# A change to a kernel

A Trainium2 kernel in raw Bass. Each change is traced through the code before it is run; then its result is given, and at the end why.

## The inputs

The reference program's inputs, by name, type and shape:

~~~text
x: float32 [16, 512, 384]
adj: float32 [16, 512, 512]
L0_gnn_Wq: float32 [384, 384]
L0_gnn_bq: float32 [384]
L0_gnn_Wk: float32 [384, 384]
L0_gnn_bk: float32 [384]
L0_gnn_Wv: float32 [384, 384]
L0_gnn_bv: float32 [384]
L0_gnn_beta: float32 []
L1_gnn_Wq: float32 [384, 384]
L1_gnn_Wk: float32 [384, 384]
L1_gnn_Wv: float32 [384, 384]
L1_gnn_bv: float32 [384]
L1_gnn_Wo: float32 [384, 384]
L1_gnn_bo: float32 [384]
~~~

## The kernel

This version passes the check below.

~~~python
from contextlib import ExitStack
import concourse.bass as bass
from concourse import mybir
F32 = mybir.dt.float32
F32R = mybir.dt.float32r
ACT = mybir.ActivationFunctionType
ALU = mybir.AluOpType
AX = mybir.AxisListType
B, N, D, H = 16, 512, 384, 12
HD = D // H
P = 128
NT = N // P
DT = D // P
HC = P // HD
STEPS = DT
TILES = HC * NT
UNITS = 2 * NT
KS = 3 * HD
RING = 4
TRING = 3
SCORE_UNITS = [range(0, 3), range(3, 6), range(6, 9), range(9, 12), range(12, 15), range(15, 16), (), ()]
HEAD_UNITS = [next(u for u, r in enumerate(SCORE_UNITS) if NT * j + NT - 1 in r) for j in range(HC)]
def per_graph(layer):
    kinds = {"scores": H * NT, "qk": 2 * DT, "hT": DT, "v": NT, "post": NT}
    return {**kinds, "zero": DT, "spread": DT} if layer else kinds
def chunk_ahead(c, n):
    return (c + n) // DT, (c + n) % DT
def extras(c, u, layer):
    d1, a1 = chunk_ahead(c, 1)
    d2, a2 = chunk_ahead(c, 2)
    out = [("scores", d1, a1 * TILES + n) for n in SCORE_UNITS[u]]
    out += [("shift", d1, a1 * HC + j) for j in range(HC) if HEAD_UNITS[j] == u]
    if u < 2:
        out += [("qk", d2, 2 * a2 + u)]
    if u == 3 and layer:
        out += [("zero", d2, a2), ("spread", 0, c)]
    if c == 0:
        out += {3: [("stats", 1, 0)], 4: [("post", -1, 0), ("post", -1, 1)], 5: [("relu", 1, 0), ("post", -1, 2), ("post", -1, 3)],
                7: [("hT", 1, i) for i in range(DT)]}.get(u, [])
    if c == 0 and u >= 4:
        out += [("bias", 1, u - 4)]
    if c > 0 and u in (5, 7):
        out += [("v", 1, 2 * (c - 1) + (u - 5) // 2)]
    return out
def opening(layer):
    zero = [[("zero", 1, a)] if layer else [] for a in range(2)]
    out = [("stats", 1, 0), ("relu", 1, 0)] + [("hT", 1, i) for i in range(DT)]
    out += [("qk", 1, 0), ("qk", 1, 1)] + zero[0] + [("bias", 1, i) for i in range(NT)] + [("v", 1, i) for i in range(NT)]
    out += [("qk", 1, 2), ("qk", 1, 3)] + zero[1]
    for j in range(HC):
        out += [("scores", 1, j * NT + t) for t in range(NT)] + [("shift", 1, j)]
    return out
def closing():
    return [("post", -1, i) for i in range(NT)]
def runs(part, d):
    return not (part == "first" and d < 0 or part == "last" and d > 0)
class Ring:
    def __init__(self, layer):
        kinds = per_graph(layer)
        body = [i for c in range(STEPS) for u in range(UNITS) for i in extras(c, u, layer) if i[0] in kinds]
        self.slot, self.before = {}, {}
        last = [None] * RING
        for part, graph in (("opening", -1), ("first", 0), ("middle", 1), ("middle again", 2), ("last", 3), ("closing", 4)):
            items = {"opening": opening(layer), "closing": closing()}.get(part, body)
            for at, (kind, d, i) in enumerate(x for x in items if x[0] in kinds):
                if not runs(part, d):
                    continue
                s = at % RING
                p = last[s]
                self.slot[part, kind, d, i] = s
                self.before[part, kind, d, i] = None if p is None else (p[0], p[1] - graph, p[2])
                last[s] = (kind, graph + d, i)
        for (part, *item), s in self.slot.items():
            if part == "middle again":
                assert self.slot["middle", *item] == s
                assert self.before["middle", *item] == self.before[part, *item]
def layer_program(nc, layer, x_in, adj, wq, wk, wv, wo, bq, bk, bv, bo, beta, x_out, mem):
    scale = float(HD) ** -0.5 if layer == 0 else float(D) ** -0.5
    masked = -(2.0 ** 56)
    ring = Ring(layer)
    kinds = per_graph(layer)
    m = mem
    with ExitStack() as ctx:
        def sem(name):
            return ctx.enter_context(nc.semaphore(f"{name}_{layer}"))
        weights_in, x_loaded, adj_loaded = sem("weights_in"), sem("x_loaded"), sem("adj_loaded")
        res_loaded, stacked, x_stored = sem("res_loaded"), sem("stacked"), sem("x_stored")
        const_set, ident_cleared, beta_done = sem("const_set"), sem("ident_cleared"), sem("beta_done")
        ready = {k: sem(f"{k}_ready") for k in kinds}
        probT_ready, pv_done = sem("probT_ready"), sem("pv_done")
        done = {k: sem(f"{k}_done") for k in kinds}
        shift_step, shift_done, exp_done = sem("shift_step"), sem("shift_done"), sem("exp_done")
        den_done, recip_done = sem("den_done"), sem("recip_done")
        probT_act, probT_dve, hi_done, ksum_done, o_done = (
            sem("probT_act"), sem("probT_dve"), sem("hi_done"), sem("ksum_done"), sem("o_done"))
        stats_done, mv_done, rstd_step, h_done = sem("stats_done"), sem("mv_done"), sem("rstd_step"), sem("h_done")
        mask_done, bias_done, biassum_done = sem("mask_done"), sem("bias_done"), sem("biassum_done")
        res_done = sem("res_done")
        block = ctx.enter_context(nc.Block())
        STACK_DMAS = 6 * HC
        WEIGHTS = 6 if layer else 7
        def nth(kind, b, i):
            return kinds[kind] * b + i + 1
        def bodies(eng, body):
            body("first", 0, 0)
            with eng.Fori(0, (B - 2) // 2) as pair:
                body("middle", pair * 2 + 1, 1)
                body("middle", pair * 2 + 2, 0)
            body("last", B - 1, (B - 1) % 2)
        def slab(par, a, d=0):
            return (par + d + a) % 2
        @block.sync
        def _(sp):
            for dst, src in ((m.wq, wq), (m.wk, wk), (m.wv, wv)) + (((m.wo, wo),) if layer else ()):
                sp.dma_start(dst[:], src.rearrange("(t p) n -> p t n", p=P)).then_inc(weights_in, 16)
            for dst, src in [(m.bvb, bv)] + ([(m.bob, bo)] if layer else []):
                sp.dma_start(dst[:], src.rearrange("(a n) -> a n", a=1).to_broadcast([P, D])).then_inc(weights_in, 16)
            if layer == 0:
                sp.dma_start(m.bq[:], bq).then_inc(weights_in, 16)
                sp.dma_start(m.bk[:], bk).then_inc(weights_in, 16)
                sp.dma_start(m.beta[:], beta.rearrange("(a n) -> a n", a=1).to_broadcast([P, 1])).then_inc(weights_in, 16)
            def load_graph(b, par):
                sp.dma_start(m.xin[:], x_in[b].rearrange("(t p) n -> p t n", p=P)).then_inc(x_loaded, 16)
                sp.dma_start(m.bias[par][:], adj[b].rearrange("(t p) n -> p t n", p=P)).then_inc(adj_loaded, 16)
            def load_residual(b):
                sp.dma_start(m.res[:], x_in[b].rearrange("(t p) n -> p t n", p=P)).then_inc(res_loaded, 16)
            def stack(b, a, to, half):
                sp.wait_ge(done["qk"], nth("qk", b, 2 * a + half))
                dst = (m.qst, m.kst)[half][to]
                for j in range(HC):
                    for g, src in enumerate(((m.qhi, m.qhi, m.qlo), (m.khi, m.klo, m.khi))[half]):
                        sp.dma_start(dst[HD * g:HD * (g + 1), j, :].bitcast(F32),
                                     src[HD * j:HD * (j + 1), :].bitcast(F32)).then_inc(stacked, 16)
            def store(b):
                if layer:
                    sp.wait_ge(done["post"], nth("post", b, NT - 1))
                else:
                    sp.wait_ge(res_done, NT * (b + 1) + 2)
                sp.dma_start(x_out[b].rearrange("(t p) n -> p t n", p=P), m.res[:]).then_inc(x_stored, 16)
            def body(part, b, par):
                for c in range(STEPS):
                    if c == 0 and runs(part, 1):
                        load_graph(b + 1, 1 - par)
                    for u in range(UNITS):
                        for kind, d, i in extras(c, u, layer):
                            if kind == "qk" and runs(part, d):
                                stack(b + d, i // 2, slab(par, i // 2, d), i % 2)
                    if c == 0 and part != "first":
                        store(b - 1)
                    if c == 0:
                        if part != "first":
                            sp.wait_ge(x_stored, 16 * b)
                        load_residual(b)
            load_graph(0, 0)
            for kind, d, i in opening(layer):
                if kind == "qk":
                    stack(0, i // 2, i // 2 % 2, i % 2)
            bodies(sp, body)
            store(B - 1)
            sp.wait_ge(x_stored, 16 * B)
        @block.tensor
        def _(pe):
            def item(part, kind, d, i, b, par):
                g = b + d
                to = m.ring[:, ring.slot[part, kind, d, i], :]
                before = ring.before[part, kind, d, i]
                if before is not None:
                    k0, d0, i0 = before
                    pe.wait_ge(done[k0], nth(k0, b + d0, i0))
                if kind == "hT":
                    pe.wait_ge(h_done, NT * (g + 1))
                    for t in range(NT):
                        last = nc.tensor.transpose(to[:, P * t:P * (t + 1)], m.xin[:, t, P * i:P * (i + 1)], m.ident[:])
                if kind == "qk":
                    pe.wait_ge(done["hT"], nth("hT", g, DT - 1))
                    w, a = (m.wq, m.wk)[i % 2], i // 2
                    for t in range(DT):
                        last = nc.tensor.matmul(to, w[:, t, P * a:P * (a + 1)], m.hT[:, t, :], start=t == 0, stop=t == DT - 1)
                if kind == "v":
                    for t in range(DT):
                        last = nc.tensor.matmul(to[:, 0:D], m.hT[:, t, P * i:P * (i + 1)], m.wv[:, t, :], start=t == 0, stop=t == DT - 1)
                if kind == "scores":
                    a, j, t = i // TILES, i // NT % HC, i % NT
                    if i % TILES == 0:
                        pe.wait_ge(stacked, 16 * STACK_DMAS * (DT * g + a + 1))
                    at = slab(par, a, d)
                    last = nc.tensor.matmul(to, m.qst[at][0:KS, j, P * t:P * (t + 1)], m.kst[at][0:KS, j, :], start=True, stop=True)
                if kind == "zero":
                    pe.wait_ge(ksum_done, DT * g + i + 1)
                    for t in range(NT):
                        last = nc.tensor.matmul(to[:, HC * t:HC * (t + 1)], m.qhi[:, P * t:P * (t + 1)], m.ksum[:], start=True, stop=True)
                if kind == "spread":
                    pe.wait_ge(recip_done, DT * g + i + 1)
                    for t in range(NT):
                        for j in range(HC):
                            last = nc.tensor.matmul(to[HD * j:HD * (j + 1), P * t:P * (t + 1)],
                                                    m.recip[par][:, t, HC * i + j:HC * i + j + 1].to_broadcast([P, HD]),
                                                    m.ident[:], start=True, stop=True)
                if kind == "post":
                    if i == 0:
                        pe.wait_ge(o_done, DT * (g + 1))
                    for t in range(DT):
                        o = m.oT[:, t, P * i:P * (i + 1)]
                        if layer:
                            last = nc.tensor.matmul(to[:, 0:D], o, m.wo[:, t, :], start=t == 0, stop=t == DT - 1)
                        else:
                            last = nc.tensor.transpose(to[:, P * t:P * (t + 1)], o, m.ident[:])
                last.then_inc(ready[kind], 1)
            def pv(s, first, par, c, kt):
                pe.wait_ge(probT_act, UNITS * s + 2 * kt + 2)
                pe.wait_ge(probT_dve, UNITS * s + 2 * kt + 2)
                if kt == 0 and not first:
                    pe.wait_ge(o_done, s)
                for j in range(HC):
                    last = nc.tensor.matmul(m.psO[HD * j:HD * (j + 1), :], m.v[par][:, kt, P * c + HD * j:P * c + HD * (j + 1)],
                                            m.probT[:, kt % 2, j, :], start=kt == 0, stop=kt == NT - 1)
                last.then_inc(pv_done, 1)
            def body(part, b, par):
                for c in range(STEPS):
                    s = DT * b + c
                    opens = part == "first" and c == 0
                    if c == 0:
                        pe.wait_ge(done["v"], nth("v", b, NT - 1))
                    for u in range(UNITS):
                        kt, pair = u // 2, u % 2
                        for kind, d, i in extras(c, u, layer):
                            if kind == "scores" and runs(part, d):
                                item(part, kind, d, i, b, par)
                        for n in range(2):
                            j, use = 2 * pair + n, 2 * u + n
                            if kt == 0:
                                pe.wait_ge(exp_done, TILES * s + NT * (j + 1))
                            if not (opens and use < TRING):
                                pe.wait_ge((probT_dve, probT_act)[n], UNITS * s + u - 1 + n)
                            for t in range(NT):
                                last = nc.tensor.transpose(m.psT[:, (2 * UNITS * c + use) % TRING, P * t:P * (t + 1)],
                                                           m.prob[slab(par, c)][:, j, t, P * kt:P * (kt + 1)], m.ident[:])
                            last.then_inc(probT_ready, 1)
                        if u == 0 and not opens:
                            pv(s - 1, part == "first" and c == 1, par if c else 1 - par, (c - 1) % DT, NT - 1)
                        for kind, d, i in extras(c, u, layer):
                            if kind in kinds and kind != "scores" and runs(part, d):
                                item(part, kind, d, i, b, par)
                        if u in (2, 4, 6):
                            pv(s, opens, par, c, u // 2 - 1)
            pe.wait_ge(const_set, m.consts)
            pe.wait_ge(weights_in, 16 * WEIGHTS)
            for kind, d, i in opening(layer):
                if kind in kinds:
                    item("opening", kind, d, i, -1, 1)
            bodies(pe, body)
            pv(DT * B - 1, False, (B - 1) % 2, DT - 1, NT - 1)
            for kind, d, i in closing():
                item("closing", kind, d, i, B, B % 2)
        @block.vector
        def _(dve):
            def carry(u):
                nc.vector.memset(m.tick[:, u:u + 1], 0.0)
            def item(part, kind, d, i, b, par):
                g = b + d
                if kind in kinds:
                    frm = m.ring[:, ring.slot[part, kind, d, i], :]
                if kind == "scores":
                    a, j, t = i // TILES, i // NT % HC, i % NT
                    nc.vector.tensor_tensor_reduce(out=m.prob[slab(par, a, d)][:, j, t, :], in0=frm, in1=m.bias[(par + d) % 2][:, t, :],
                                                   scale=1.0, scalar=-3.0e38, op0=ALU.add, op1=ALU.max,
                                                   accum_out=m.max[:, t, j:j + 1]).then_inc(done["scores"], 1)
                if kind == "shift":
                    a, j = i // HC, i % HC
                    q = DT * g + a
                    dve.wait_ge(done["scores"], nth("scores", g, NT * i + NT - 1))
                    top, shift = m.max[:, :, j], m.shift[:, :, j]
                    if not (part == "opening"):
                        dve.wait_ge(exp_done, TILES * (q - 1) + NT * (j + 1))
                    if layer == 0:
                        nc.vector.tensor_scalar(shift, top, -scale, None, ALU.mult).then_inc(shift_done, 1)
                    else:
                        n = 2 * (HC * q + j)
                        nc.vector.tensor_scalar(m.topzero[:], top, 0.0, 1.0e30, ALU.is_equal, ALU.mult).then_inc(shift_step, 1)
                        dve.wait_ge(shift_step, n + 1)
                        nc.vector.scalar_tensor_tensor(out=m.mark[:], in0=m.rowsum[slab(par, a, d)][:, :, j], scalar=0.0, in1=m.topzero[:],
                                                       op0=ALU.is_equal, op1=ALU.mult).then_inc(shift_step, 1)
                        dve.wait_ge(shift_step, n + 2)
                        nc.vector.scalar_tensor_tensor(out=shift, in0=top, scalar=-scale, in1=m.mark[:],
                                                       op0=ALU.mult, op1=ALU.subtract).then_inc(shift_done, 1)
                if kind == "zero":
                    dve.wait_ge(ready["zero"], nth("zero", g, i))
                    if i == 0:
                        dve.wait_ge(biassum_done, g + 1)
                    nc.vector.tensor_tensor(m.rowsum[slab(par, i, d)][:], frm[:, 0:TILES].rearrange("p (t j) -> p t j", t=NT),
                                            m.biassum[(par + d) % 2][:].to_broadcast([P, NT, HC]), ALU.add).then_inc(done["zero"], 1)
                if kind == "qk":
                    a = i // 2
                    dve.wait_ge(hi_done, nth("qk", g, i))
                    hi, lo = ((m.qhi, m.qlo), (m.khi, m.klo))[i % 2]
                    b1 = (m.bq, m.bk)[i % 2][:, a:a + 1] if layer == 0 else 0.0
                    if layer and i % 2:
                        nc.vector.tensor_scalar(m.ksum[:], m.headmask[:], m.ksum1[:], None, ALU.mult).then_inc(ksum_done, 1)
                    nc.vector.scalar_tensor_tensor(out=lo[:], in0=frm, scalar=b1, in1=hi[:].bitcast(F32),
                                                   op0=ALU.add, op1=ALU.subtract).then_inc(done["qk"], 1)
                if kind == "v":
                    dve.wait_ge(ready["v"], nth("v", g, i))
                    nc.vector.tensor_tensor(m.v[(par + d) % 2][:, i, :], frm[:, 0:D], m.bvb[:], ALU.add).then_inc(done["v"], 1)
                if kind == "stats":
                    dve.wait_ge(x_loaded, 16 * (g + 1))
                    for t in range(NT):
                        nc.vector.bn_stats(m.stats[:, t, :], m.xin[:, t, :]).then_inc(stats_done, 1)
                    if part != "opening":
                        dve.wait_ge(h_done, NT * g)
                    dve.wait_ge(stats_done, NT * (g + 1))
                    carry(UNITS)
                    for t in range(NT):
                        nc.vector.bn_aggr(m.mv[:, t, :], m.stats[:, t, :]).then_inc(mv_done, 1)
                if kind == "bias":
                    bias = m.bias[(par + d) % 2][:, i, :]
                    n = NT * g + i
                    if i == 0:
                        dve.wait_ge(adj_loaded, 16 * (g + 1))
                    if layer == 0:
                        if not (part == "opening" and i == 0):
                            dve.wait_ge(bias_done, n)
                        nc.vector.tensor_scalar(m.mask[:], bias, 0.0, masked, ALU.is_le, ALU.mult).then_inc(mask_done, 1)
                        dve.wait_ge(mask_done, n + 1)
                        nc.vector.scalar_tensor_tensor(out=bias, in0=bias, scalar=m.betas[:], in1=m.mask[:],
                                                       op0=ALU.mult, op1=ALU.add).then_inc(bias_done, 1)
                    else:
                        nc.vector.tensor_scalar(bias, bias, 2.0 / scale, None, ALU.mult).then_inc(bias_done, 1)
                        if i == NT - 1:
                            dve.wait_ge(bias_done, n + 1)
                            nc.vector.tensor_reduce(m.biassum[(par + d) % 2][:], m.bias[(par + d) % 2][:], AX.X,
                                                    ALU.add).then_inc(biassum_done, 1)
                if kind == "post":
                    dve.wait_ge(ready["post"], nth("post", g, i))
                    if layer:
                        if i == 0:
                            dve.wait_ge(res_done, g + 1)
                        nc.vector.tensor_tensor(m.res[:, i, :], frm[:, 0:D], m.res[:, i, :], ALU.add).then_inc(done["post"], 1)
                    else:
                        dve.wait_ge(res_done, NT * g + i + 1)
                        nc.vector.tensor_tensor(m.onorm[:, i % 2, :].rearrange("p (h e) -> p h e", h=H),
                                                frm[:, 0:D].rearrange("p (h e) -> p h e", h=H),
                                                m.recip[(par + d) % 2][:, i, :].rearrange("p (h o) -> p h o", o=1).to_broadcast([P, H, HD]),
                                                ALU.mult).then_inc(done["post"], 1)
            def o_out(s, c):
                dve.wait_ge(pv_done, NT * (s + 1))
                dve.wait_ge(done["spread"], s + 1)
                nc.vector.tensor_tensor(m.oT[:, c, :], m.psO[:], m.rspread[:], ALU.mult).then_inc(o_done, 1)
            def body(part, b, par):
                for c in range(STEPS):
                    s = DT * b + c
                    opens = part == "first" and c == 0
                    for u in range(UNITS):
                        kt, pair = u // 2, u % 2
                        todo = [x for x in extras(c, u, layer) if runs(part, x[1])]
                        tiles = [x for x in todo if x[0] == "scores"]
                        if tiles:
                            _, d, i = tiles[-1]
                            if tiles[0][2] == 0:
                                dve.wait_ge(bias_done, NT * (b + d + 1))
                            dve.wait_ge(ready["scores"], nth("scores", b + d, i))
                            carry(u)
                        for kind, d, i in tiles:
                            item(part, kind, d, i, b, par)
                        if u == 0:
                            dve.wait_ge(exp_done, TILES * (s + 1))
                            if not opens:
                                dve.wait_ge(recip_done, s)
                            nc.vector.tensor_scalar(m.den[:], m.sums[slab(par, c)][:], 1.0e-30, None, ALU.add).then_inc(den_done, 1)
                            dve.wait_ge(den_done, s + 1)
                            nc.vector.reciprocal(m.recip[par][:, :, HC * c:HC * (c + 1)], m.den[:]).then_inc(recip_done, 1)
                        if u == 0 and layer and not opens:
                            o_out(s - 1, (c - 1) % DT)
                        dve.wait_ge(probT_ready, 2 * UNITS * s + 2 * u + 2)
                        if not (opens and kt < 2):
                            dve.wait_ge(pv_done, NT * s + kt - 1)
                        nc.vector.tensor_copy(m.probT[:, kt % 2, 2 * pair + 1, :],
                                              m.psT[:, (2 * UNITS * c + 2 * u + 1) % TRING, :]).then_inc(probT_dve, 1)
                        for kind, d, i in todo:
                            if kind != "scores":
                                item(part, kind, d, i, b, par)
            dve.wait_ge(weights_in, 16 * WEIGHTS)
            dve.wait_ge(const_set, m.consts)
            if layer == 0:
                nc.vector.tensor_scalar(m.betas[:], m.beta[:], 1.0 / scale, None, ALU.mult).then_inc(beta_done, 1)
                dve.wait_ge(beta_done, 1)
            for kind, d, i in opening(layer):
                if kind == "zero" and i == 0:
                    continue
                if kind == "scores":
                    if i == 0:
                        dve.wait_ge(bias_done, NT)
                    dve.wait_ge(ready["scores"], nth("scores", 0, i))
                item("opening", kind, d, i, -1, 1)
                if kind == "bias" and i == NT - 1 and layer:
                    item("opening", "zero", 1, 0, -1, 1)
            bodies(dve, body)
            if layer:
                o_out(DT * B - 1, DT - 1)
            for kind, d, i in closing():
                item("closing", kind, d, i, B, B % 2)
        @block.scalar
        def _(act):
            def item(part, kind, d, i, b, par):
                g = b + d
                if kind in kinds:
                    frm = m.ring[:, ring.slot[part, kind, d, i], :]
                if kind == "shift":
                    a, j = i // HC, i % HC
                    q = DT * g + a
                    at = slab(par, a, d)
                    act.wait_ge(shift_done, HC * q + j + 1)
                    if j == 0 and not (part == "opening" or part == "first" and a <= 1 and d == 0):
                        act.wait_ge(den_done, q - 1)
                    for t in range(NT):
                        tile = m.prob[at][:, j, t, :]
                        nc.scalar.activation(tile, tile, ACT.Exp, bias=m.shift[:, t, j:j + 1], scale=scale,
                                             accum_out=m.sums[at][:, t, j:j + 1]).then_inc(exp_done, 1)
                if kind == "relu":
                    act.wait_ge(rstd_step, 4 * (g + 1))
                    for t in range(NT):
                        nc.scalar.activation(m.xin[:, t, :], m.xin[:, t, :], ACT.Relu, bias=m.nmr[:, t:t + 1],
                                             scale=m.rstd[:, t:t + 1]).then_inc(h_done, 1)
                if kind == "hT":
                    act.wait_ge(ready["hT"], nth("hT", g, i))
                    nc.scalar.activation(m.hT[:, i, :], frm, ACT.Copy).then_inc(done["hT"], 1)
                if kind == "qk":
                    act.wait_ge(ready["qk"], nth("qk", g, i))
                    a = i // 2
                    if not (part == "opening" and a == 0):
                        act.wait_ge(stacked, 16 * STACK_DMAS * (DT * g + a))
                    if layer == 0:
                        nc.scalar.activation((m.qhi, m.khi)[i % 2][:], frm, ACT.Identity,
                                             bias=(m.bq, m.bk)[i % 2][:, a:a + 1]).then_inc(hi_done, 1)
                    elif i % 2 == 0:
                        nc.scalar.activation(m.qhi[:], frm, ACT.Copy).then_inc(hi_done, 1)
                    else:
                        nc.scalar.activation(m.khi[:], frm, ACT.Copy, accum_out=m.ksum1[:]).then_inc(hi_done, 1)
                if kind == "spread":
                    act.wait_ge(ready["spread"], nth("spread", g, i))
                    if not (part == "first" and i == 0):
                        act.wait_ge(o_done, DT * g + i)
                    nc.scalar.activation(m.rspread[:], frm, ACT.Copy).then_inc(done["spread"], 1)
            def o_out(s, c):
                act.wait_ge(pv_done, NT * (s + 1))
                nc.scalar.activation(m.oT[:, c, :], m.psO[:], ACT.Copy).then_inc(o_done, 1)
            def body(part, b, par):
                for c in range(STEPS):
                    s = DT * b + c
                    opens = part == "first" and c == 0
                    for u in range(UNITS):
                        kt, pair = u // 2, u % 2
                        act.wait_ge(probT_ready, 2 * UNITS * s + 2 * u + 1)
                        if not (opens and kt < 2):
                            act.wait_ge(pv_done, NT * s + kt - 1)
                        nc.scalar.activation(m.probT[:, kt % 2, 2 * pair, :],
                                             m.psT[:, (2 * UNITS * c + 2 * u) % TRING, :], ACT.Copy).then_inc(probT_act, 1)
                        if u == 0 and layer == 0 and not opens:
                            o_out(s - 1, (c - 1) % DT)
                        for kind, d, i in extras(c, u, layer):
                            if runs(part, d):
                                item(part, kind, d, i, b, par)
            act.wait_ge(weights_in, 16 * WEIGHTS)
            for kind, d, i in opening(layer):
                item("opening", kind, d, i, -1, 1)
            bodies(act, body)
            if layer == 0:
                o_out(DT * B - 1, DT - 1)
        @block.gpsimd
        def _(pool):
            def item(part, kind, d, i, b, par):
                g = b + d
                if kind == "relu":
                    n = 4 * g
                    pool.wait_ge(mv_done, NT * (g + 1))
                    if part != "opening":
                        pool.wait_ge(h_done, NT * g)
                    nc.gpsimd.tensor_tensor(m.veps[:], m.mv[:, :, 1], m.eps[:], ALU.add).then_inc(rstd_step, 1)
                    pool.wait_ge(rstd_step, n + 1)
                    nc.gpsimd.tensor_tensor(m.rstd[:], m.veps[:], m.neghalf[:], ALU.pow).then_inc(rstd_step, 1)
                    pool.wait_ge(rstd_step, n + 2)
                    nc.gpsimd.tensor_tensor(m.meanr[:], m.mv[:, :, 0], m.rstd[:], ALU.mult).then_inc(rstd_step, 1)
                    pool.wait_ge(rstd_step, n + 3)
                    nc.gpsimd.tensor_tensor(m.nmr[:], m.meanr[:], m.negone[:], ALU.mult).then_inc(rstd_step, 1)
                if kind == "post" and layer == 0:
                    if i == 0:
                        pool.wait_ge(res_loaded, 16 * (g + 1))
                    pool.wait_ge(done["post"], nth("post", g, i))
                    nc.gpsimd.tensor_tensor(m.res[:, i, :], m.res[:, i, :], m.onorm[:, i % 2, :], ALU.add).then_inc(res_done, 1)
            def body(part, b, par):
                for c in range(STEPS):
                    for u in range(UNITS):
                        for kind, d, i in extras(c, u, layer):
                            if runs(part, d):
                                item(part, kind, d, i, b, par)
                    if c == DT - 1 and layer:
                        pool.wait_ge(res_loaded, 16 * (b + 1))
                        nc.gpsimd.tensor_tensor(m.res[:], m.res[:], m.bob[:].rearrange("p (a n) -> p a n", a=1).to_broadcast([P, NT, D]),
                                                ALU.add).then_inc(res_done, 1)
            if layer == 0:
                nc.gpsimd.memset(m.onorm[:], 0.0).then_inc(res_done, 2)
            nc.gpsimd.memset(m.neghalf[:], -0.5).then_inc(const_set, 1)
            nc.gpsimd.memset(m.negone[:], -1.0).then_inc(const_set, 1)
            nc.gpsimd.memset(m.eps[:], 1e-5).then_inc(const_set, 1)
            nc.gpsimd.memset(m.ident[:], 0.0).then_inc(ident_cleared, 1)
            nc.gpsimd.memset(m.headmask[:], 1.0).then_inc(ident_cleared, 1)
            pool.wait_ge(ident_cleared, 2)
            nc.gpsimd.affine_select(out=m.ident[:], in_=m.ident[:], compare_op=ALU.not_equal, fill=1.0, base=0,
                                    pattern=[[-1, P]], channel_multiplier=1).then_inc(const_set, 1)
            nc.gpsimd.affine_select(out=m.headmask[:], in_=m.headmask[:], compare_op=ALU.is_ge, fill=0.0, base=0,
                                    pattern=[[-HD, HC]], channel_multiplier=1).then_inc(ident_cleared, 1)
            pool.wait_ge(ident_cleared, 3)
            nc.gpsimd.affine_select(out=m.headmask[:], in_=m.headmask[:], compare_op=ALU.is_ge, fill=0.0, base=HD - 1,
                                    pattern=[[HD, HC]], channel_multiplier=-1).then_inc(const_set, 1)
            pool.wait_ge(const_set, m.consts)
            if layer:
                pool.wait_ge(weights_in, 16 * WEIGHTS)
            for kind, d, i in opening(layer):
                item("opening", kind, d, i, -1, 1)
            bodies(pool, body)
            for kind, d, i in closing():
                item("closing", kind, d, i, B, B % 2)
class Memory:
    def __init__(self, nc, ctx):
        def sb(name, shape, dt=F32):
            return ctx.enter_context(nc.sbuf_tensor(name, shape, dt))
        def ps(name, shape):
            return ctx.enter_context(nc.psum_tensor(name, shape, F32))
        self.consts = 5
        self.wq, self.wk, self.wv, self.wo = (sb(n, [P, DT, D]) for n in ("wq", "wk", "wv", "wo"))
        self.bq, self.bk = sb("bq", [P, DT]), sb("bk", [P, DT])
        self.bvb, self.bob = sb("bvb", [P, D]), sb("bob", [P, D])
        self.beta, self.betas = sb("beta", [P, 1]), sb("betas", [P, 1])
        self.ident, self.headmask = sb("ident", [P, P]), sb("headmask", [P, HC])
        self.neghalf, self.negone, self.eps = (sb(n, [P, NT]) for n in ("neghalf", "negone", "eps"))
        self.xin, self.res = sb("xin", [P, NT, D]), sb("res", [P, NT, D])
        self.stats, self.mv = sb("stats", [P, NT, 6]), sb("mv", [P, NT, 2])
        self.veps, self.rstd, self.meanr, self.nmr = (sb(n, [P, NT]) for n in ("veps", "rstd", "meanr", "nmr"))
        self.hT = sb("hT", [P, DT, N])
        self.qhi, self.qlo, self.khi, self.klo = (sb(n, [P, N], F32R) for n in ("qhi", "qlo", "khi", "klo"))
        self.qst = [sb(f"qst{a}", [P, HC, N], F32R) for a in range(2)]
        self.kst = [sb(f"kst{a}", [P, HC, N], F32R) for a in range(2)]
        self.v = [sb(f"v{i}", [P, NT, D]) for i in range(2)]
        self.bias = [sb(f"bias{i}", [P, NT, N]) for i in range(2)]
        self.biassum = [sb(f"biassum{i}", [P, NT, 1]) for i in range(2)]
        self.mask = sb("mask", [P, N])
        self.prob = [sb(f"prob{i}", [P, HC, NT, N]) for i in range(2)]
        self.probT = sb("probT", [P, 2, HC, N])
        self.max, self.shift = sb("max", [P, NT, HC]), sb("shift", [P, NT, HC])
        self.topzero, self.mark = sb("topzero", [P, NT]), sb("mark", [P, NT])
        self.rowsum = [sb(f"rowsum{i}", [P, NT, HC]) for i in range(2)]
        self.sums = [sb(f"sums{i}", [P, NT, HC]) for i in range(2)]
        self.den = sb("den", [P, NT, HC])
        self.recip = [sb(f"recip{i}", [P, NT, H]) for i in range(2)]
        self.rspread = sb("rspread", [P, N])
        self.ksum1, self.ksum = sb("ksum1", [P, 1]), sb("ksum", [P, HC], F32R)
        self.tick = sb("tick", [P, UNITS + 1])
        self.oT, self.onorm = sb("oT", [P, DT, N]), sb("onorm", [P, 2, D])
        self.psT = ps("psT", [P, TRING, N])
        self.psO = ps("psO", [P, N])
        self.ring = ps("ring", [P, RING, N])
def two_attention_layers(nc: bass.Bass, x, adj, wq0, bq0, wk0, bk0, wv0, bv0, beta0, wq1, wk1, wv1, bv1, wo1, bo1, out):
    x1 = nc.dram_tensor("x_between", [B, N, D], F32, kind="Internal").ap()
    with ExitStack() as ctx:
        mem = Memory(nc, ctx)
        layer_program(nc, 0, x, adj, wq0, wk0, wv0, None, bq0, bk0, bv0, None, beta0, x1, mem)
        layer_program(nc, 1, x1, adj, wq1, wk1, wv1, wo1, None, None, bv1, bo1, None, out, mem)
def kernel(x, adj, L0_gnn_Wq, L0_gnn_bq, L0_gnn_Wk, L0_gnn_bk, L0_gnn_Wv, L0_gnn_bv, L0_gnn_beta,
           L1_gnn_Wq, L1_gnn_Wk, L1_gnn_Wv, L1_gnn_bv, L1_gnn_Wo, L1_gnn_bo):
    import numpy as _np
    import concourse.bacc as _bacc
    from concourse import mybir as _mybir
    from concourse.bass_utils import run_bass_kernel_spmd as _run
    def columns(a):
        return _np.asarray(a).reshape(-1, 128).T
    ins = {
        "x": x, "adj": adj,
        "wq0": L0_gnn_Wq, "bq0": columns(L0_gnn_bq), "wk0": L0_gnn_Wk, "bk0": columns(L0_gnn_bk),
        "wv0": L0_gnn_Wv, "bv0": L0_gnn_bv, "beta0": _np.asarray(L0_gnn_beta).reshape(1),
        "wq1": _np.asarray(L1_gnn_Wq).T, "wk1": _np.asarray(L1_gnn_Wk).T, "wv1": _np.asarray(L1_gnn_Wv).T,
        "bv1": L1_gnn_bv, "wo1": _np.asarray(L1_gnn_Wo).T, "bo1": L1_gnn_bo,
    }
    nc = _bacc.Bacc("TRN2", target_bir_lowering=False, num_devices=1)
    arrays, args = {}, []
    for name, a in ins.items():
        a = _np.ascontiguousarray(a)
        arrays[f"in_{name}"] = a
        args.append(nc.dram_tensor(f"in_{name}", a.shape, _mybir.dt.from_np(a.dtype), kind="ExternalInput").ap())
    out = nc.dram_tensor("out_x", (16, 512, 384), _mybir.dt.float32, kind="ExternalOutput").ap()
    two_attention_layers(nc, *args, out)
    r = _run(nc, [arrays], core_ids=[0])
    return r.results[0]["out_x"]
~~~

## The check

Each version is built for the chip and then run in the instruction-level simulator with its race detector on. The run must end, and the outputs must be finite and agree with the reference within bounds. A version can fail by a data race, a semaphore race, a deadlock, NaN or inf, wrong values, a read of memory that it has not written, or a refusal by the build. The simulator fills memory that was never written with NaN and refuses most reads of bytes that still belong to an earlier tile. The race detector takes semaphore waits and drains, with what follows from them, as order. Queue order serves between TensorE's matmuls and transposes, except in the row-tile case below; on another engine it does not order a compute instruction's write after an earlier compute instruction's read, whatever the distance. It also counts as data races, when nothing orders them, two engines on one PSUM bank and 32-partition quadrant, reads included; two matmuls from different row tiles of one tiling mode into one bank and quadrant; and two Pool instructions in which different Q7 cores both read or both write the same 16 partitions, the cores being counted from each operand's start partition. A wait on an engine's compute instruction covers its earlier compute instructions. Most reads of SBUF or PSUM bytes last written under another tensor's name are refused, padding included.

## Change 1, to the kernel above

~~~diff
--- before.py
+++ after.py
@@ -19,6 +19,7 @@
 RING = 4
 TRING = 3
 SCORE_UNITS = [range(0, 3), range(3, 6), range(6, 9), range(9, 12), range(12, 15), range(15, 16), (), ()]
+EXP_UNITS = [(), (), range(0, 3), range(3, 6), range(6, 9), range(9, 12), range(12, 14), range(14, 16)]
 HEAD_UNITS = [next(u for u, r in enumerate(SCORE_UNITS) if NT * j + NT - 1 in r) for j in range(HC)]
 def per_graph(layer):
     kinds = {"scores": H * NT, "qk": 2 * DT, "hT": DT, "v": NT, "post": NT}
@@ -32,16 +33,22 @@
     out += [("shift", d1, a1 * HC + j) for j in range(HC) if HEAD_UNITS[j] == u]
     if u < 2:
         out += [("qk", d2, 2 * a2 + u)]
-    if u == 3 and layer:
-        out += [("zero", d2, a2), ("spread", 0, c)]
+    if u == 5 and layer:
+        out += [("zero", d2, a2)]
+    if u == 6 and layer:
+        out += [("spread", 0, c)]
     if c == 0:
         out += {3: [("stats", 1, 0)], 4: [("post", -1, 0), ("post", -1, 1)], 5: [("relu", 1, 0), ("post", -1, 2), ("post", -1, 3)],
                 7: [("hT", 1, i) for i in range(DT)]}.get(u, [])
     if c == 0 and u >= 4:
         out += [("bias", 1, u - 4)]
-    if c > 0 and u in (5, 7):
-        out += [("v", 1, 2 * (c - 1) + (u - 5) // 2)]
+    if c > 0 and u in (4, 6):
+        out += [("v", 1, 2 * (c - 1) + (u - 4) // 2)]
     return out
+def late(c, u, layer):
+    before = extras(c, u - 1, layer) if u else extras(c - 1, UNITS - 1, layer) if c else []
+    assert not (u == UNITS - 1 and c == STEPS - 1 and [x for x in extras(c, u, layer) if x[0] in per_graph(layer)])
+    return [x for x in before if x[0] in per_graph(layer) and x[0] != "scores"]
 def opening(layer):
     zero = [[("zero", 1, a)] if layer else [] for a in range(2)]
     out = [("stats", 1, 0), ("relu", 1, 0)] + [("hT", 1, i) for i in range(DT)]
@@ -84,7 +91,8 @@
         def sem(name):
             return ctx.enter_context(nc.semaphore(f"{name}_{layer}"))
         weights_in, x_loaded, adj_loaded = sem("weights_in"), sem("x_loaded"), sem("adj_loaded")
-        res_loaded, stacked, x_stored = sem("res_loaded"), sem("stacked"), sem("x_stored")
+        res_loaded, x_stored = sem("res_loaded"), sem("x_stored")
+        stacked = (sem("stacked_q"), sem("stacked_k"))
         const_set, ident_cleared, beta_done = sem("const_set"), sem("ident_cleared"), sem("beta_done")
         ready = {k: sem(f"{k}_ready") for k in kinds}
         probT_ready, pv_done = sem("probT_ready"), sem("pv_done")
@@ -97,7 +105,7 @@
         mask_done, bias_done, biassum_done = sem("mask_done"), sem("bias_done"), sem("biassum_done")
         res_done = sem("res_done")
         block = ctx.enter_context(nc.Block())
-        STACK_DMAS = 6 * HC
+        STACK_DMAS = 3 * HC
         WEIGHTS = 6 if layer else 7
         def nth(kind, b, i):
             return kinds[kind] * b + i + 1
@@ -119,45 +127,23 @@
                 sp.dma_start(m.bq[:], bq).then_inc(weights_in, 16)
                 sp.dma_start(m.bk[:], bk).then_inc(weights_in, 16)
                 sp.dma_start(m.beta[:], beta.rearrange("(a n) -> a n", a=1).to_broadcast([P, 1])).then_inc(weights_in, 16)
-            def load_graph(b, par):
-                sp.dma_start(m.xin[:], x_in[b].rearrange("(t p) n -> p t n", p=P)).then_inc(x_loaded, 16)
-                sp.dma_start(m.bias[par][:], adj[b].rearrange("(t p) n -> p t n", p=P)).then_inc(adj_loaded, 16)
-            def load_residual(b):
-                sp.dma_start(m.res[:], x_in[b].rearrange("(t p) n -> p t n", p=P)).then_inc(res_loaded, 16)
             def stack(b, a, to, half):
                 sp.wait_ge(done["qk"], nth("qk", b, 2 * a + half))
                 dst = (m.qst, m.kst)[half][to]
                 for j in range(HC):
                     for g, src in enumerate(((m.qhi, m.qhi, m.qlo), (m.khi, m.klo, m.khi))[half]):
                         sp.dma_start(dst[HD * g:HD * (g + 1), j, :].bitcast(F32),
-                                     src[HD * j:HD * (j + 1), :].bitcast(F32)).then_inc(stacked, 16)
-            def store(b):
-                if layer:
-                    sp.wait_ge(done["post"], nth("post", b, NT - 1))
-                else:
-                    sp.wait_ge(res_done, NT * (b + 1) + 2)
-                sp.dma_start(x_out[b].rearrange("(t p) n -> p t n", p=P), m.res[:]).then_inc(x_stored, 16)
+                                     src[HD * j:HD * (j + 1), :].bitcast(F32)).then_inc(stacked[half], 16)
             def body(part, b, par):
                 for c in range(STEPS):
-                    if c == 0 and runs(part, 1):
-                        load_graph(b + 1, 1 - par)
                     for u in range(UNITS):
                         for kind, d, i in extras(c, u, layer):
                             if kind == "qk" and runs(part, d):
                                 stack(b + d, i // 2, slab(par, i // 2, d), i % 2)
-                    if c == 0 and part != "first":
-                        store(b - 1)
-                    if c == 0:
-                        if part != "first":
-                            sp.wait_ge(x_stored, 16 * b)
-                        load_residual(b)
-            load_graph(0, 0)
             for kind, d, i in opening(layer):
                 if kind == "qk":
                     stack(0, i // 2, i // 2 % 2, i % 2)
             bodies(sp, body)
-            store(B - 1)
-            sp.wait_ge(x_stored, 16 * B)
         @block.tensor
         def _(pe):
             def item(part, kind, d, i, b, par):
@@ -182,7 +168,8 @@
                 if kind == "scores":
                     a, j, t = i // TILES, i // NT % HC, i % NT
                     if i % TILES == 0:
-                        pe.wait_ge(stacked, 16 * STACK_DMAS * (DT * g + a + 1))
+                        for half in range(2):
+                            pe.wait_ge(stacked[half], 16 * STACK_DMAS * (DT * g + a + 1))
                     at = slab(par, a, d)
                     last = nc.tensor.matmul(to, m.qst[at][0:KS, j, P * t:P * (t + 1)], m.kst[at][0:KS, j, :], start=True, stop=True)
                 if kind == "zero":
@@ -359,7 +346,7 @@
                                 dve.wait_ge(bias_done, NT * (b + d + 1))
                             dve.wait_ge(ready["scores"], nth("scores", b + d, i))
                             carry(u)
-                        for kind, d, i in tiles:
+                        for kind, d, i in tiles + [x for x in late(c, u, layer) if runs(part, x[1])]:
                             item(part, kind, d, i, b, par)
                         if u == 0:
                             dve.wait_ge(exp_done, TILES * (s + 1))
@@ -376,7 +363,7 @@
                         nc.vector.tensor_copy(m.probT[:, kt % 2, 2 * pair + 1, :],
                                               m.psT[:, (2 * UNITS * c + 2 * u + 1) % TRING, :]).then_inc(probT_dve, 1)
                         for kind, d, i in todo:
-                            if kind != "scores":
+                            if kind not in kinds:
                                 item(part, kind, d, i, b, par)
             dve.wait_ge(weights_in, 16 * WEIGHTS)
             dve.wait_ge(const_set, m.consts)
@@ -404,17 +391,17 @@
                 g = b + d
                 if kind in kinds:
                     frm = m.ring[:, ring.slot[part, kind, d, i], :]
-                if kind == "shift":
-                    a, j = i // HC, i % HC
+                if kind == "exp":
+                    a, j, t = i // TILES, i // NT % HC, i % NT
                     q = DT * g + a
                     at = slab(par, a, d)
-                    act.wait_ge(shift_done, HC * q + j + 1)
-                    if j == 0 and not (part == "opening" or part == "first" and a <= 1 and d == 0):
+                    if t == 0:
+                        act.wait_ge(shift_done, HC * q + j + 1)
+                    if i % TILES == 0 and not (part == "opening" or part == "first" and a <= 1 and d == 0):
                         act.wait_ge(den_done, q - 1)
-                    for t in range(NT):
-                        tile = m.prob[at][:, j, t, :]
-                        nc.scalar.activation(tile, tile, ACT.Exp, bias=m.shift[:, t, j:j + 1], scale=scale,
-                                             accum_out=m.sums[at][:, t, j:j + 1]).then_inc(exp_done, 1)
+                    tile = m.prob[at][:, j, t, :]
+                    nc.scalar.activation(tile, tile, ACT.Exp, bias=m.shift[:, t, j:j + 1], scale=scale,
+                                         accum_out=m.sums[at][:, t, j:j + 1]).then_inc(exp_done, 1)
                 if kind == "relu":
                     act.wait_ge(rstd_step, 4 * (g + 1))
                     for t in range(NT):
@@ -427,7 +414,7 @@
                     act.wait_ge(ready["qk"], nth("qk", g, i))
                     a = i // 2
                     if not (part == "opening" and a == 0):
-                        act.wait_ge(stacked, 16 * STACK_DMAS * (DT * g + a))
+                        act.wait_ge(stacked[i % 2], 16 * STACK_DMAS * (DT * g + a))
                     if layer == 0:
                         nc.scalar.activation((m.qhi, m.khi)[i % 2][:], frm, ACT.Identity,
                                              bias=(m.bq, m.bk)[i % 2][:, a:a + 1]).then_inc(hi_done, 1)
@@ -449,6 +436,9 @@
                     opens = part == "first" and c == 0
                     for u in range(UNITS):
                         kt, pair = u // 2, u % 2
+                        for kind, d, i in late(c, u, layer):
+                            if runs(part, d):
+                                item(part, kind, d, i, b, par)
                         act.wait_ge(probT_ready, 2 * UNITS * s + 2 * u + 1)
                         if not (opens and kt < 2):
                             act.wait_ge(pv_done, NT * s + kt - 1)
@@ -456,17 +446,34 @@
                                              m.psT[:, (2 * UNITS * c + 2 * u) % TRING, :], ACT.Copy).then_inc(probT_act, 1)
                         if u == 0 and layer == 0 and not opens:
                             o_out(s - 1, (c - 1) % DT)
+                        d, a = chunk_ahead(c, 1)
+                        for n in EXP_UNITS[u] if runs(part, d) else ():
+                            item(part, "exp", d, a * TILES + n, b, par)
                         for kind, d, i in extras(c, u, layer):
-                            if runs(part, d):
+                            if kind not in kinds and runs(part, d):
                                 item(part, kind, d, i, b, par)
             act.wait_ge(weights_in, 16 * WEIGHTS)
             for kind, d, i in opening(layer):
                 item("opening", kind, d, i, -1, 1)
+                if kind == "shift":
+                    for t in range(NT):
+                        item("opening", "exp", d, i * NT + t, -1, 1)
             bodies(act, body)
             if layer == 0:
                 o_out(DT * B - 1, DT - 1)
         @block.gpsimd
         def _(pool):
+            def load_graph(b, par):
+                pool.dma_start(m.xin[:], x_in[b].rearrange("(t p) n -> p t n", p=P)).then_inc(x_loaded, 16)
+                pool.dma_start(m.bias[par][:], adj[b].rearrange("(t p) n -> p t n", p=P)).then_inc(adj_loaded, 16)
+            def load_residual(b):
+                pool.dma_start(m.res[:], x_in[b].rearrange("(t p) n -> p t n", p=P)).then_inc(res_loaded, 16)
+            def store(b):
+                if layer:
+                    pool.wait_ge(done["post"], nth("post", b, NT - 1))
+                else:
+                    pool.wait_ge(res_done, NT * (b + 1) + 2)
+                pool.dma_start(x_out[b].rearrange("(t p) n -> p t n", p=P), m.res[:]).then_inc(x_stored, 16)
             def item(part, kind, d, i, b, par):
                 g = b + d
                 if kind == "relu":
@@ -487,11 +494,18 @@
                     pool.wait_ge(done["post"], nth("post", g, i))
                     nc.gpsimd.tensor_tensor(m.res[:, i, :], m.res[:, i, :], m.onorm[:, i % 2, :], ALU.add).then_inc(res_done, 1)
             def body(part, b, par):
+                if runs(part, 1):
+                    load_graph(b + 1, 1 - par)
                 for c in range(STEPS):
                     for u in range(UNITS):
                         for kind, d, i in extras(c, u, layer):
                             if runs(part, d):
                                 item(part, kind, d, i, b, par)
+                    if c == 0:
+                        if part != "first":
+                            store(b - 1)
+                            pool.wait_ge(x_stored, 16 * b)
+                        load_residual(b)
                     if c == DT - 1 and layer:
                         pool.wait_ge(res_loaded, 16 * (b + 1))
                         nc.gpsimd.tensor_tensor(m.res[:], m.res[:], m.bob[:].rearrange("p (a n) -> p a n", a=1).to_broadcast([P, NT, D]),
@@ -512,6 +526,7 @@
             nc.gpsimd.affine_select(out=m.headmask[:], in_=m.headmask[:], compare_op=ALU.is_ge, fill=0.0, base=HD - 1,
                                     pattern=[[HD, HC]], channel_multiplier=-1).then_inc(const_set, 1)
             pool.wait_ge(const_set, m.consts)
+            load_graph(0, 0)
             if layer:
                 pool.wait_ge(weights_in, 16 * WEIGHTS)
             for kind, d, i in opening(layer):
@@ -519,6 +534,8 @@
             bodies(pool, body)
             for kind, d, i in closing():
                 item("closing", kind, d, i, B, B % 2)
+            store(B - 1)
+            pool.wait_ge(x_stored, 16 * B)
 class Memory:
     def __init__(self, nc, ctx):
         def sb(name, shape, dt=F32):
~~~

### Trace

1. Hunks in order.
 - `EXP_UNITS` spreads 16 exponentials over units 2 to 7.
 - `extras` moves zero to u=5, spread to u=6 and v to u in (4, 6).
 - `late` returns the previous unit's ring items other than scores.
 - `stacked` becomes two semaphores, and `STACK_DMAS` goes from 6*HC to 3*HC.
 - The sync queue loses `load_graph`, `load_residual`, `store` and the final `x_stored` wait.
 - PE waits both halves of `stacked`.
 - DVE and ACT run ring items through `late`.
 - ACT "shift" becomes per-tile "exp", and its qk wait uses `stacked[i % 2]`.
 - The Pool queue gains the loads and stores: `load_graph(b + 1, 1 - par)` at body start, `store`/`load_residual` at the end of c=0, `load_graph(0, 0)` before the opening, and the last store.
 - Touched buffers include xin, bias, res, prob, sums and the ring slots.

2. The assertion in `late`: does c=2, u=7 hold a ring item? At u=7 the scores range is empty, v is only at 4 and 6, hT only at c=0, and zero/spread at 5 and 6. A shift is not in `per_graph`. The assertion holds.

3. Does lateness make a cycle in the ring? DVE at unit u+1 waits `ready["scores"]` for its last tile before doing the late items of u. PE's score k needs the item four places earlier to be done.
 - With u=0: S S S qk, then S S S. The last S, at place 6, has predecessor place 2, a score of unit 0.
 - With c=0, u=4: S S S post0 post1, then one S at place 5, predecessor place 1.
 - At c=0, u=5, layer 1: S zero post2 post3, then spread at u=6 takes S's slot, and hT0 to hT2 at u=7 take the slots of zero, post2 and post3, which DVE finishes at its u=6.
 - At c=1, u=0 the three scores follow spread, hT0, hT1, hT2. Their predecessors are spread, hT0 and hT1, which ACT finishes by its late calls at u=7 and at c=1, u=0 before its probT wait.
 No cycle appears in these places.

4. Exponentials: is the shift ready for n=0 to 2 at u=2? Head 0 needs score tile 3, which lies in `range(3, 6)`, so `HEAD_UNITS[0]` is 1. DVE writes that shift in unit 1, and ACT waits `shift_done` at t == 0. Heads 1, 2 and 3 have their shift at units 2, 3 and 5. ACT reaches n=4 at u=3, n=8 at u=4 and n=12 at u=6, each after its shift. The opening calls "exp" for all four t after each shift. The counts of `exp_done` stay 16 per chunk, in order.

5. Stack semaphores: three DMAs for each of four heads gives 12 per half per chunk. PE waits both halves at 16*12*(DT*g+a+1). ACT before rewriting qhi waits the q half for the preceding chunk; khi waits the k half. DVE writes lo after `hi_done`, which ACT gives after that wait, so the order carries to qlo and klo.

6. Loads: what guarded xin before? In the old sync body, `load_graph(b + 1, 1 - par)` came after `stack` calls. In the opening those waited `done["qk"]` through i=3 of graph 0. A qk needs hT, and hT is the transpose of xin, so all readers of graph 0's xin were finished. In later bodies the last stack waited for qk of graph b, with the same effect. The sync queue's waits did the guarding, and the DMA has now left that queue.

7. What does Pool wait for now? The first trip, layer 0, follows its program:
 - the memsets, then `pool.wait_ge(const_set, m.consts)`, then `load_graph(0, 0)`;
 - the opening has "relu" for g=0: `pool.wait_ge(mv_done, NT * (g + 1))` is 4, then four tensor_tensor instructions with waits at `rstd_step` 1, 2 and 3, ending in the one that writes `m.nmr`;
 - no other opening kind has a branch on Pool, so nothing else is issued;
 - `body("first", 0, 0)`: `if runs(part, 1): load_graph(b + 1, 1 - par)`, which is true, so `pool.dma_start(m.xin[:], x_in[1]...)` is issued.
 The wait at `mv_done` 4 covers DVE's bn_stats reads of xin. It covers nothing on ACT or PE.

8. Who uses xin at that moment? ACT's opening "relu" waits `rstd_step` 4, raised by Pool's last instruction just before the DMA. It then runs four activations `m.xin[:, t, :], m.xin[:, t, :]`, reading and writing xin. PE afterwards transposes xin for hT0 to hT2 after `h_done` 4. Does any Pool wait on `h_done` precede the DMA? The one in "relu" is under `if part != "opening"`, and for a later g it waits NT*g, the preceding graph's relu. Inside `load_graph` there is no wait. So the DMA's write of 512x384 values into xin is ordered neither after ACT's four activations nor after PE's twelve transposes.

9. A middle trip, b=1: the next load is of graph 2. Pool in body 0 did relu for graph 1 at c=0, u=5, and `load_residual(0)`; at c=1 and c=2 in layer 0 it does nothing. It then issues `load_graph(2, ...)` at once, while ACT's relu for graph 1 and PE's hT at u=7 are pending. In layer 1 the `res_loaded` wait at c=2 adds no reader of xin. The same hole repeats on every trip.

10. Further consequences.
 - The adj load of graph 1 also raises `adj_loaded` with nothing showing that graph 0's adj load has landed. DVE's `adj_loaded` 16 can then be met by a mixture; the Trainium skill, in "DMA: Bandwidth & Descriptors", warns that two DMAs in flight on one semaphore can do this.
 - From b=1, bias[1 - par] may still be read by scores of graph b-1, as Pool waits on no late score.
 - `store` and `load_residual` keep `x_stored` between them, and store waits its producer.

11. Weighing: the ring, the exponentials and the split stack counts close. The unguarded load at the start of body "first" does not: Pool's DMA writes xin against ACT's in-place relu and PE's transposes, on every schedule. It is met in the first microseconds of layer 0, before DVE reaches its `adj_loaded` wait in the opening, so it ranks above the semaphore fault. Wrong values may follow, yet the detector should speak first. The forecast is a data race on xin.

Verdict before the run: it fails with a data race (chance of passing: 3 in 100).

### Result

The version failed with a data race.

~~~text
RaceCondition: Single-core race (core 0)
READ(xin) without proper synchronization with prior op WRITE(xin) that updates x_loaded_0 to 32, but this READ only waited on x_loaded_0 >= 16. The prior op is SDMA packets on SWDGE queue 0 (qPoolDynamic) engines 0,1,2,3,4,5,6,7,8,9,10,11,12,13,14,15 (#2 on engine 0).
Prior Instruction I-5411 :  PL DMACopy out=[dt.float32@xin_set:[[1536, 128], [384, 4], [1, 384]]] in=[dt.float32@in_x_set+196608:[[384, 128], [49152, 4], [1, 384]]] queue=qPoolDynamic mode=Copy oob_is_err=True cce_op=AluOpType.bypass single_packet=False ant_dge_precooked=False  update:S[x_loaded_0]+=16
Current Instruction I-4439 : ACT Activation wait:S[rstd_step_0]>=4 out=[dt.float32@xin_set:[[1536, 128], [1, 384]]] in=[dt.float32@xin_set:[[1536, 128], [1, 384]], dt.float32@nmr_set:[[4, 128], [1, 1]], dt.float32@rstd_set:[[4, 128], [1, 1]], 0] func=ActivationFunctionType.Relu  update:S[h_done_0]++1
~~~

## Trying a fix

Steps 7 and 8 found this. I-5411 is Pool's load of graph 1, raising x_loaded_0 to 32; I-4439 is ACT's opening relu, ordered only after 16. Restoring the lost `done["qk"]` wait for item 3 also closes step 10's adj_loaded and bias holes.

~~~diff
--- before.py
+++ after.py
@@ -496,4 +496,5 @@
             def body(part, b, par):
                 if runs(part, 1):
+                    pool.wait_ge(done["qk"], nth("qk", b, 3))
                     load_graph(b + 1, 1 - par)
                 for c in range(STEPS):
~~~

DVE's qk item 3 of graph b follows the hT transposes, the relu, the adj_loaded wait and the last scores of graph b-1, so both DMAs come after every earlier user. DVE reaches it in the opening or at c=2, u=2 of the preceding body, needing nothing Pool issues later, so no deadlock is expected. The main risk is a second race in the late items or exponentials, hidden so far by the early stop. Chance of passing: 86 in 100.

The patched version passed the check.

The pass confirms that Pool's load now comes after every use that the detector checks; the patched version was not run on a chip. It cures the fault with the wait that the sync queue had. The load can no longer overlap the stretch between the last scores of graph b-1 and qk item 3, which two narrower waits could free. The other Pool DMAs need no mending: each `store` and each later `load_residual` has a wait of its own, and the first `load_residual` of a layer has no earlier user of `res` in that layer.

## Why change 1 failed

A DMA that overwrites a buffer must be ordered after the buffer's earlier readers and writers; here that order has to come from the waits on its issuing queue, with what follows from them. Pool's `rstd_step` 4 only releases ACT's relu; it does not say that the relu has run.

In the passing kernel `load_graph(b + 1, 1 - par)` stood after `stack`, whose waits gave that order.

The values could be wrong on a chip too: the Trainium skill's architecture overview says that engines run in parallel and synchronize only through semaphores, so graph 1 could overwrite graph 0's activations.

The trace in hindsight. The forecast was right. Steps 7 and 8 decided it, and both hold: Pool's only wait concerning xin's users was `mv_done` 4, which covers bn_stats and neither ACT's four activations nor PE's twelve transposes. The message names the ACT side; the PE side was not reported.

The failing run does not settle step 10's two doubts. The patched version closes both by order on DVE. Qk item 3 of graph b follows DVE's `adj_loaded` wait for graph b, and it follows the last scores of graph b-1, which read `bias[1 - par]`.

To carry over. When a DMA moves from one queue to another, list what the old queue's waits implied about the destination's last readers and writers, and check that the new queue's waits, on the same events or on later ones, still imply it before the buffer is reloaded.
